# A change to a kernel

A Trainium2 kernel in raw Bass. Each change is traced through the code before it is run; then its result is given, and at the end why.

## The inputs

From the reference program:

~~~python
kernel_name = 'mk_adj_resnorm_d4_adj_r2_6f4469'
~~~

The reference program's inputs, by name, type and shape:

~~~text
x: float32 [8, 1024, 128]
adj: int32 [8, 1024, 1024]
L0_gnn_W: float32 [256, 128]
L0_gnn_b: float32 [128]
L1_gnn_W: float32 [128, 128]
L1_gnn_b: float32 [128]
L1_gnn_a: float32 [256]
L2_gnn_W: float32 [128, 128]
L2_gnn_a: float32 [256, 1]
L3_gnn_att_W: float32 [128, 128]
L3_gnn_W0: float32 [128, 128]
L3_gnn_b0: float32 [128]
L3_gnn_W1: float32 [128, 128]
L3_gnn_b1: float32 [128]
~~~

## The kernel

This version passes the check below. Parts that the changes do not touch are left out, as marked.

~~~python
import concourse.bass as bass
from concourse import mybir
from contextlib import ExitStack
F32 = mybir.dt.float32
BF16 = mybir.dt.bfloat16
F32R = mybir.dt.float32r
I32 = mybir.dt.int32
U32 = mybir.dt.uint32
ALU = mybir.AluOpType
ACT = mybir.ActivationFunctionType
AX = mybir.AxisListType
P = 128
# ... lines 13 to 15 left out
GROUP = 4
PARTS = 3
HALF = 4
# ... lines 19 to 30 left out
        self.sem = ctx.enter_context(nc.semaphore(name))
        self.per, self.unit, self.ahead = per, unit, ahead
        self.extra = 0 if first is None else first - per
    def at(self, b, k):
        extra = 0 if isinstance(b, int) and b == 0 else self.extra
        return b * (self.per * self.unit) + (k + self.ahead + extra) * self.unit
    def raised_by(self, instruction):
        return instruction.then_inc(self.sem, self.unit)
class Steps:
    def __init__(self, eng):
        self.settle = eng.drain
    def done(self, instruction):
# ... lines 43 to 64 stand in the diff
    return SAMPLES - gathered_slots(b)
def tops(b):
# ... lines 67 to 69 left out
def exists(b, ahead, graphs, in_loop):
    return in_loop or b + ahead < graphs
def build_graph_layers(nc, x, adj, w0, b0, w1, b1, a1, w2, a2, watt, w3a, b3a, w3b, b3b, out):
    B, N, C = x.shape
    T = N // P
    PAIRS = T // 2
# ... lines 76 to 78 left out
    TOP = tops(1)
# ... lines 80 to 84 left out
    with ExitStack() as ctx:
        def sb(name, shape, dt=F32):
            return ctx.enter_context(nc.sbuf_tensor(name, shape, dt))
        def ps(name, shape, dt=F32):
            return ctx.enter_context(nc.psum_tensor(name, shape, dt))
        def signal(name, per, unit=1, ahead=0, first=None):
            return Signal(ctx, nc, name, per, unit, ahead, first)
        ident = sb("ident", [P, P])
        ident_bf = sb("ident_bf", [P, P], BF16)
# ... lines 94 to 97 left out
        w0_sb = sb("w0_sb", [P, 2, P])
# ... lines 99 to 112 left out
        adj_in = sb("adj_in", [P, 2, N], I32)
        adj_bf = sb("adj_bf", [P, 2, N], BF16)
# ... lines 115 to 121 stand in the diff
        top_keys = sb("top_keys", [P, 2, TOP])
# ... lines 123 to 129 stand in the diff
        row_f = sb("row_f", [P, 2, GATHERED])
        rows = sb("rows", [P, T, GATHERED], U32)
# ... lines 132 to 136 left out
        pooled = sb("pooled", [P, T, C])
        xs = [sb(f"xs{i}", [P, T, C]) for i in range(2)]
        xt = sb("xt", [P, N])
        row_gain = sb("row_gain", [P, N])
        queries = row_gain
        work = sb("work", [P, 3, N])
# ... lines 143 to 149 stand in the diff
        bias_rest = work[0:PARTS, 2, 0:4 * P].rearrange("p (b a c) -> p b a c", b=4, a=1)
        bias_part = work[0:PARTS, 2, 4 * P:6 * P].bitcast(BF16).rearrange("p (b a c) -> p b a c", b=4, a=1)
# ... lines 152 to 156 left out
        iso_row = work[0:1, 2, :]
# ... lines 158 to 166 left out
        col_gap = sb("col_gap", [P, T])
        col_gain = sb("col_gain", [P, T])
# ... lines 169 to 183 stand in the diff
        low, high = big[:, 0:N], big[:, N:2 * N]
        low_t = low.rearrange("p (t c) -> p t c", t=T)
        high_t = high.rearrange("p (t c) -> p t c", t=T)
        heads = big[:, :].rearrange("p (t c) -> p t c", t=T)
        side_t = side[:, :].rearrange("p (t c) -> p t c", t=T)
        halves = [slice(0, 512), slice(512, 1024)]
# ... lines 190 to 202 left out
        x_loaded = [signal(f"x_loaded{i}", 1, 8) for i in range(2)]
        out_stored = signal("out_stored", 1, 16, ahead=1)
        adj_converted = signal("adj_converted", T)
# ... lines 206 to 210 left out
        rows_ready = signal("rows_ready", PAIRS)
# ... lines 212 to 215 left out
        rows_pooled = signal("rows_pooled", T)
        pooled_turned = signal("pooled_turned", 2)
        pooled_t_ready = signal("pooled_t_ready", 2)
        x_turned = signal("x_turned", 8)
        xt_ready = signal("xt_ready", 8)
# ... lines 221 to 229 stand in the diff
        row_psum = signal("row_psum", 2)
        shifts_ready = signal("shifts_ready", 2)
# ... lines 232 to 244 left out
        xw_ready = signal("xw_ready", 4)
# ... lines 246 to 251 left out
        att_heads = signal("att_heads", 4)
        att_tanh = signal("att_tanh", 4, ahead=1)
# ... lines 254 to 266 left out
        def _(sp):
            def load_adj(b, t, freed=None, count=None):
                source = adj_tiles[b, t]
                if freed is not None:
                    sp.wait_ge(freed.sem, count)
                    sp.sem_inc(loads_begun, 1)
                adj_loaded[t % 2].raised_by(sp.dma_start(adj_in[:, t % 2, :], source))
            def load_next(b, t):
                load_adj(b, t, adj_converted, adj_converted.at(b, t - 1))
            def load_x(b, slot):
                if not (isinstance(b, int) and b < 2):
                    sp.wait_ge(out_stored.sem, out_stored.at(b - 1, 0))
                sp.dma_start(xs[slot][:, :, :], x_tiles[b]).then_inc(x_loaded[slot].sem, 16)
# ... lines 280 to 290 stand in the diff
                    elif t < 2 and exists(b, 1, B, in_loop):
                        load_adj(b, t, adj_converted, adj_converted.at(b + 1, T - 1 + t))
                    else:
                        load_adj(b, t, adj_narrowed, adj_narrowed.at(b, t - 1))
# ... lines 295 to 303 stand in the diff
                load_adj(0, t)
            load_x(0, 0)
            for dst, src in loads:
                with nc.allow_non_contiguous_dma(reason="small weights"):
# ... lines 308 to 314 stand in the diff
                graph(two * 2 + 1, 1, True)
            for b in range(LOOPED, B):
                graph(b, b % 2, False)
            sp.wait_ge(out_stored.sem, out_stored.at(B, 0))
        @block.gpsimd
        def _(pool):
            nc.gpsimd.memset(ident[:, :], 0.0).then_inc(consts, 1)
# ... lines 322 to 335 left out
            steps = (count_through, 1), (count_rest, -1)
# ... lines 337 to 339 left out
            for k, (table, step) in enumerate(steps):
                nc.gpsimd.affine_select(out=table[:, :], in_=table[:, :], compare_op=ALU.is_gt, fill=0.0, base=0,
                                        pattern=[[step, P]], channel_multiplier=-step).then_inc(counting, 1)
            pool.wait_ge(counting, 4)
            for k, (table, step) in enumerate(steps):
                nc.gpsimd.affine_select(out=table[:, :], in_=table[:, :], compare_op=ALU.not_equal, fill=1.0, base=0,
                                        pattern=[[step, P]], channel_multiplier=-step).then_inc(consts, 1)
            def gather(b, t):
                if t % 2 == 0:
                    pool.wait_ge(rows_ready.sem, rows_ready.at(b, t // 2 + 1))
                if t >= RING:
                    pool.wait_ge(rows_pooled.sem, rows_pooled.at(b, t - RING + 1))
                elif not (isinstance(b, int) and b == 0):
                    before = max(range(t, T, RING))
                    pool.wait_ge(rows_pooled.sem, rows_pooled.at(b, before + 1 - T))
# ... lines 355 to 365 left out
        def _(act):
            def convert(b, slot, pair, graph, place):
                for t in (2 * pair, 2 * pair + 1):
                    act.wait_ge(adj_loaded[t % 2].sem, adj_loaded[t % 2].at(graph, place + 1))
                    adj_converted.raised_by(nc.scalar.activation(
                        adj_bf[:, t % 2, :], adj_in[:, t % 2, :], ACT.Copy,
                        accum_out=degree[slot][:, t:t + 1]))
            def narrow(b, t, place):
                act.wait_ge(adj_loaded[t % 2].sem, adj_loaded[t % 2].at(b, place + t // 2 + 1))
# ... lines 375 to 381 left out
            def take_count(b, h, j):
                act.wait_ge(count_psum.sem, count_psum.at(b, T * h + j + 1))
                if j == 0 and not (isinstance(b, int) and b == 0):
                    act.wait_ge(hot_ready.sem, hot_ready.at(b, (h - 1) * PICKED * CHUNKS))
                count_taken.raised_by(nc.scalar.copy(running[h][:, j, :], spare[:, :]))
            def feed(b, slot, layer, part, in_loop):
# ... lines 388 to 412 stand in the diff
                    act.wait_ge(xw_psum.sem, xw_psum.at(b, 2 * step + h + 1))
                    xw_ready.raised_by(nc.scalar.copy(values[:, tiles, 0:C], src[:, tiles, :]))
            def gat(b, slot, layer, in_loop):
# ... lines 416 to 428 left out
                for t in range(T):
                    if t % HALF == 0:
                        act.wait_ge(z_psum.sem, z_psum.at(b, 2 * l + t // HALF + 1))
                    last = nc.scalar.activation(values[:, t, 0:C], high_t[:, t, :], ACT.Copy,
                                                scale=values[:, t, C:C + 1])
# ... lines 434 to 438 left out
                for t in range(T):
# ... lines 440 to 442 left out
                    last = nc.scalar.activation(exp_part[:, t, :], heads[:, t, 0:C], ACT.Exp,
                                                scale=recip[:, t:t + 1])
                    if t % 4 == 3:
# ... lines 446 to 464 stand in the diff
                for t in range(T + 2):
                    if t < T:
# ... lines 467 to 474 left out
                    if t >= 2:
                        act.wait_ge(att_turned.sem, att_turned.at(b, t - 1))
                        att_t_ready.raised_by(nc.scalar.copy(probs_t[:, :, (t - 2) * P:(t - 1) * P], side_t))
# ... lines 478 to 496 stand in the diff
                    take_turned(b, b, t)
            act.wait_ge(consts, N_CONST)
            att_tanh.raised_by(nc.scalar.copy(ident_bf[:, :], ident[:, :]))
            nc.scalar.mul(ident_masked[:, :], ident[:, :], MASKED)
            nc.scalar.copy(group_key[:, :], group_key_i).then_inc(setup_done, 1)
# ... lines 502 to 509 left out
            nc.scalar.mul(neg_score_bias[:, 1:2], side[:, 256:257], 0.0).then_inc(setup_done, 1)
# ... lines 511 to 515 left out
            for j in range(T):
                take_count(0, 0, j)
# ... lines 518 to 527 stand in the diff
            for b in range(LOOPED, B):
                graph(b, b % 2, False)
        @block.tensor
        def _(pe):
            def turn_adj(b, slot, t):
                pe.wait_ge(adj_converted.sem, adj_converted.at(b, t + 1))
                if not (isinstance(b, int) and b == 0 and t == 0):
                    pe.wait_ge(adj_t_ready.sem, adj_t_ready.at(b, t))
                for j in range(T):
                    last = nc.tensor.transpose(turn[:, j, :], adj_bf[:, t % 2, j * P:(j + 1) * P], ident_bf[:, :])
                adj_turned.raised_by(last)
            def pack(b, slot, pair):
                if not (isinstance(b, int) and b == 0 and pair == 0):
                    pe.wait_ge(packed_read.sem, packed_read.at(b, pair))
                for t in (2 * pair, 2 * pair + 1):
                    pe.wait_ge(adj_t_ready.sem, adj_t_ready.at(b, t + 1))
                    for j in range(T):
                        last = nc.tensor.matmul(packed[:, t % 2, j * GP:(j + 1) * GP],
                                                adj_t[slot][:, j, t * P:(t + 1) * P], pack_w[:, :],
                                                start=True, stop=True)
                packed_ready.raised_by(last)
            def spare_counted(b, h):
                pe.wait_ge(count_taken.sem, count_taken.at(b, T * h + T))
            def spare_maxed(b, q):
                pe.wait_ge(pick_maxed.sem, pick_maxed.at(b, q + 1))
            def spare_turned(b, t):
                pe.wait_ge(adj_t_ready.sem, adj_t_ready.at(b, t + 1))
            def count(b, slot, h, j):
                if j:
                    pe.wait_ge(count_taken.sem, count_taken.at(b, T * h + j))
                    nc.tensor.matmul(spare[:, :], count_rest[:, :], adj_t[slot][:, j - 1, halves[h]], start=False,
                                     stop=False, skip_group_check=True)
                count_psum.raised_by(nc.tensor.matmul(spare[:, :], count_through[:, :], adj_t[slot][:, j, halves[h]],
                                                      start=(j == 0), stop=(j == T - 1), skip_group_check=True))
# ... lines 562 to 578 left out
            def feed(b, slot, layer, in_loop):
                ahead, pair = FEED[layer]
                if exists(b, ahead, B, in_loop):
                    feed_pair(b + ahead, (slot + ahead) % 2, pair)
            def add_bias(dst, i):
                for h in range(2):
                    nc.tensor.matmul(dst[:, HALF * h:HALF * h + HALF, :], ones_bf[:, :],
                                     bias_parts[:, i, :, :].to_broadcast([PARTS, HALF, P]),
                                     start=True, stop=False, skip_group_check=True)
            def project(dst, w, tiles, biased):
                for t in tiles:
                    last = nc.tensor.matmul(dst[:, t, :], xt[:, t * P:(t + 1) * P], w, start=not biased,
# ... lines 591 to 603 stand in the diff
                turn_x(b, slot, layer)
                for h in range(2):
                    pe.wait_ge(xt_ready.sem, xt_ready.at(b, 2 * layer + h + 1))
# ... lines 607 to 623 left out
                pe.wait_ge(col_row_read.sem, col_row_read.at(b, layer))
                if l == 0:
# ... lines 626 to 639 stand in the diff
                    if t == HALF:
                        pe.wait_ge(z_ready.sem, z_ready.at(b, layer))
                    nc.tensor.matmul(heads[:, t, 0:C + 1], iso_row[:, t * P:(t + 1) * P], value_sum[:, :],
                                     start=(t % 2 == 0), stop=False, skip_group_check=True)
                for j in range(T):
                    pe.wait_ge(gat_probs.sem, gat_probs.at(b, l * T + j + 1))
                    for t in range(T):
                        last = nc.tensor.matmul(heads[:, t, 0:C + 1], probs_t[:, j, t * P:(t + 1) * P],
                                                values[:, j, :], start=False, stop=(j == T - 1),
                                                skip_group_check=True)
                        if j == T - 1 and t % 2 == 1:
# ... lines 651 to 696 stand in the diff
                for h in range(2):
                    pe.wait_ge(xt_ready.sem, xt_ready.at(b, 6 + h + 1))
                    last = nc.tensor.matmul(high[:, halves[h]], watt_sb[:, :], xt[:, halves[h]], start=True,
# ... lines 700 to 705 left out
                pe.wait_ge(xw_ready.sem, xw_ready.at(b, 2))
# ... lines 707 to 711 left out
                for t in range(T + 2):
                    if t < T:
# ... lines 714 to 719 left out
                        for half in halves:
                            last = nc.tensor.matmul((low, high)[t % 2][:, half], ident_masked[:, :],
                                                    adj_less_1[:, t % 2, half], start=False, stop=True,
                                                    skip_group_check=True)
# ... lines 724 to 736 left out
                    if t in ATTENTION_PICKS and exists(b, 1, B, in_loop):
                        spare_maxed(b + 1, ATTENTION_PICKS[t] - 1)
                        pick(b + 1, ATTENTION_PICKS[t])
                att_heads.raised_by(first_step(0, range(4, T)))
# ... lines 741 to 772 stand in the diff
                feed_pair(0, 0, pair)
            pe.wait_ge(weights, WEIGHTS_IN)
# ... lines 775 to 798 left out
            for q in range(2 * PICKED_FIRST):
# ... lines 800 to 802 left out
                if q in FIRST_FEEDS:
                    spare_maxed(0, q)
                    feed_pair(1, 1, FIRST_FEEDS[q])
                    spare_turned(1, 2 * FIRST_FEEDS[q] + 1)
# ... lines 807 to 812 stand in the diff
            for b in range(LOOPED, B):
                graph(b, b % 2, False)
        @block.vector
        def _(dve):
            steps = Steps(dve)
            done, settle, link = steps.done, steps.settle, steps.link
# ... lines 819 to 830 left out
            def find_keys(b, slot, pair):
                two = slice(2 * pair, 2 * pair + 2)
                dve.wait_ge(packed_ready.sem, packed_ready.at(b, pair + 1))
# ... lines 834 to 844 left out
            def find_members(b, slot, pair):
# ... lines 846 to 868 left out
                if pair == PAIRS - 1:
                    dve.wait_ge(rows_ready.sem, rows_ready.at(b, PAIRS))
                    link(nc.vector.tensor_scalar(row_base[:, :], row_base[:, :], float(N), None, ALU.add))
            def pool_tile(b, slot, t):
# ... lines 873 to 875 left out
                if t == 0 and not (isinstance(b, int) and b == 0):
                    dve.wait_ge(pooled_turned.sem, pooled_turned.at(b, 0))
# ... lines 878 to 882 left out
            def side_work(b, slot, place, in_loop):
                stages = {"keys": find_keys, "members": find_members, "pool": pool_tile}
                for stage, ahead, i in SIDE[place]:
                    if exists(b, ahead, B, in_loop):
                        stages[stage](b + ahead, (slot + ahead) % 2, i)
            def split_x(b, slot):
                dve.wait_ge(x_loaded[slot].sem, x_loaded[slot].at(b, 2 - slot))
                if not (isinstance(b, int) and b == 0):
                    dve.wait_ge(hot_used.sem, hot_used.at(b, 0))
                link(nc.vector.tensor_copy(x_parts[0][:, :, :], xs[slot][:, :, :]))
                x_split.raised_by(nc.vector.tensor_tensor(x_parts[1][:, :, :], xs[slot][:, :, :],
                                                          x_parts[0][:, :, :].bitcast(F32), ALU.subtract))
            def make_hot(b, q):
                h, s = divmod(q, picked_slots(b))
                per = T // CHUNKS
                for c in range(CHUNKS):
                    dve.wait_ge(count_taken.sem, count_taken.at(b, T * h + per * (c + 1)))
                    if q or not (isinstance(b, int) and b == 0):
                        dve.wait_ge(hot_used.sem, hot_used.at(b, CHUNKS * (q - 1) + c + 1))
                    hot_ready.raised_by(nc.vector.tensor_scalar(
                        hot[c][:, :, :], running[h][:, per * c:per * (c + 1), :],
                        float(2 * (gathered_slots(b) + s) + 1), None, ALU.is_equal))
            def max_pick(b, q):
                h, s = divmod(q, picked_slots(b))
                settle()
                dve.wait_ge(hot_used.sem, hot_used.at(b, CHUNKS * (q + 1)))
                if s == 0:
                    pick_maxed.raised_by(nc.vector.tensor_copy(best_t[:, halves[h]], spare[:, :]))
# ... lines 911 to 920 stand in the diff
                settle()
                link(nc.vector.tensor_scalar(spread[:, :], moments[:, :, 1], EPS, None, ALU.add))
                link(nc.vector.tensor_scalar(guess[:, :], spread[:, :].bitcast(I32), 1, None,
# ... lines 924 to 926 left out
                for _ in range(3):
                    link(nc.vector.tensor_tensor(error[:, :], rstd[:, :], rstd[:, :], ALU.mult))
                    link(nc.vector.scalar_tensor_tensor(out=error[:, :], in0=error[:, :], scalar=-0.5,
# ... lines 930 to 950 stand in the diff
                col_row_read.raised_by(nc.vector.tensor_reduce(top_score[:, 1:2], high, AX.X, ALU.max))
                dve.wait_ge(row_psum.sem, row_psum.at(b, layer))
# ... lines 953 to 965 left out
                dve.wait_ge(row_gain_ready.sem, row_gain_ready.at(b, layer))
                for j in range(T):
# ... lines 968 to 976 stand in the diff
                    gat_recip.raised_by(nc.vector.reciprocal(recip[:, t:t + 2], heads[:, t:t + 2, C]))
                for h in range(2):
                    tiles = slice(4 * h, 4 * h + 4)
# ... lines 980 to 983 left out
                    link(nc.vector.scalar_tensor_tensor(out=xs[slot][:, tiles, :], in0=exp_part[:, tiles, :],
                                                        scalar=1.0, in1=xs[slot][:, tiles, :],
# ... lines 986 to 1010 stand in the diff
                        dve.wait_ge(logits_psum.sem, logits_psum.at(b, t + 1))
                        row_max.raised_by(nc.vector.tensor_reduce(neg_max[:, t:t + 1], (low, high)[t % 2], AX.X,
                                                                  ALU.max, negate=True))
                    if t >= 1:
# ... lines 1015 to 1018 left out
                        diag_ready.raised_by(nc.vector.tensor_scalar(
                            recip_diag[:, (t + 1) % 2, :], ident[:, :], recip[:, t - 1:t], None, ALU.mult))
# ... lines 1021 to 1045 stand in the diff
            for pair in range(2):
                find_keys(0, 0, pair)
                find_members(0, 0, pair)
# ... lines 1049 to 1072 left out
            for q in range(1, 2 * PICKED_FIRST + 1):
                if q < 2 * PICKED_FIRST:
                    make_hot(0, q)
# ... lines 1076 to 1088 stand in the diff
            for b in range(LOOPED, B):
                graph(b, b % 2, False)
# ... lines 1091 to 1107 left out
~~~

## The check

Each version is built for the chip and then run in the instruction-level simulator with its race detector on. The run must end, and the outputs must be finite and agree with the reference within bounds. A version can fail by a data race, a semaphore race, a deadlock, NaN or inf, wrong values, a read of memory that it has not written, or a refusal by the build. The simulator fills memory that was never written with NaN and refuses most reads of bytes that still belong to an earlier tile.

## Change 1, to the kernel above

~~~diff
--- before.py
+++ after.py
@@ -43,22 +43,24 @@
         pass
     def link(self, instruction):
         self.settle()
-FIRST_TILES = 12
+FIRST_TILES = 14
 FIRST_POOL = {3: 0, 7: 1, 11: 2, 15: 3, 19: 4, 23: 5}
-FIRST_LISTS = 16
-FIRST_FEEDS = {13: 0, 17: 1}
-ATTENTION_PICKS = {2: 4, 4: 5, 6: 6}
-FEED_PLACE = {0: 0, 1: 1, 2: 2, 3: 7}
+FIRST_LISTS = {13: (0, 0), 14: (1, 0), 17: (0, 1), 20: (1, 1)}
+FIRST_FEEDS = {11: 0, 15: 1, 19: 2}
+ATTENTION_PICKS = {1: 3, 2: 4, 3: 5, 4: 6, 5: 7, 6: 8}
 FEED = {0: (1, 2), 1: (1, 3), 2: (2, 0), 3: (2, 1)}
-SIDE = {"layer 0": [("keys", 1, 1)],
-        "gat 1": [("members", 1, 1)],
-        "gat 1 heads": [("keys", 1, 2), ("pool", 1, 0)],
+FEED_PLACE = {1: 0, 2: 1, 3: 6, 0: 7}
+SIDE = {"gat 1": [],
+        "gat 1 heads": [("pool", 1, 0), ("keys", 1, 2)],
         "gat 2": [("members", 1, 2)],
         "gat 2 heads": [("keys", 1, 3), ("pool", 1, 1)],
         "attention": [("members", 1, 3), ("pool", 1, 2)],
-        "steps": [("pool", 1, 3), ("keys", 2, 0), ("members", 2, 0), ("pool", 1, 4)],
-        "last step": [("pool", 1, 5)],
-        "end": [("pool", 1, 6), ("pool", 1, 7)]}
+        "tile 1": [("pool", 1, 3)],
+        "tile 4": [("pool", 1, 4)],
+        "tile 7": [("pool", 1, 5)],
+        "steps": [("keys", 2, 0), ("members", 2, 0), ("pool", 1, 6)],
+        "last step": [("pool", 1, 7)],
+        "end": [("keys", 2, 1), ("members", 2, 1)]}
 def gathered_slots(b):
     return GATHERED_FIRST if isinstance(b, int) and b == 0 else GATHERED
 def picked_slots(b):
@@ -115,7 +117,7 @@
         adj_less_1 = sb("adj_less_1", [P, 2, N], BF16)
         adj_t = [sb(f"adj_t{i}", [P, T, N], BF16) for i in range(2)]
         degree = [sb(f"degree{i}", [P, T]) for i in range(2)]
-        isolated = [sb(f"isolated{i}", [P, T]) for i in range(2)]
+        isolated = [sb(f"isolated{i}", [P, T], BF16) for i in range(2)]
         connected = [sb(f"connected{i}", [P, T]) for i in range(2)]
         pool_floor = [sb(f"pool_floor{i}", [P, T]) for i in range(2)]
         keys = sb("keys", [P, 2, G])
@@ -123,7 +125,7 @@
         top_int = sb("top_int", [P, 2, TOP], I32)
         top_base = sb("top_base", [P, 2, TOP], I32)
         top_bit = sb("top_bit", [P, GROUP, 2, TOP], I32)
-        members = sb("members", [P, 2, GROUP, TOP])
+        members = keys[:, :, 0:GROUP * TOP].rearrange("p i (g k) -> p i g k", g=GROUP)
         top_members = sb("top_members", [P, 2, TOP])
         missing = sb("missing", [P, 2, GATHERED])
         row_base = sb("row_base", [P, 1])
@@ -143,7 +145,7 @@
         relu_part = work[:, 0, :].rearrange("p (t c) -> p t c", t=T)
         exp_part = work[:, 1, :].rearrange("p (t c) -> p t c", t=T)
         probs_t = sb("probs_t", [P, T, N])
-        pooled_t = probs_t[:, 0, :]
+        pooled_t = row_gain
         bias_in = work[0:PARTS, 1, P:P + 4 * P].rearrange("p (b a c) -> p b a c", b=4, a=1)
         gat_w = [probs_t[:, 0, 0:P], gat_w1[:, :]]
         gat_wt = [gat_wt0[:, :], probs_t[:, 0, P:2 * P]]
@@ -169,15 +171,12 @@
         recip = sb("recip", [P, T])
         neg_max = sb("neg_max", [P, T])
         row_sum = sb("row_sum", [P, T])
-        stats = sb("stats", [P, T, 6])
-        moments = sb("moments", [P, T, 2])
-        rstd = sb("rstd", [P, T])
-        spread = sb("spread", [P, T])
-        guess = sb("guess", [P, T], I32)
-        error = sb("error", [P, T])
-        offset = sb("offset", [P, T])
+        sums = [tuple(sb(f"{name}{i}", [P, T] + more, dt) for name, more, dt in (
+            ("stats", [6], F32), ("moments", [2], F32), ("rstd", [], F32), ("spread", [], F32), ("guess", [], I32),
+            ("error", [], F32), ("offset", [], F32))) for i in range(2)]
         spare = ps("spare", [P, 512])
         turn = spare[:, :].bitcast(BF16).rearrange("p (j n) -> p j n", j=T)
+        iso_turn = spare[0:1, :].bitcast(BF16)
         packed = ps("packed", [P, 2, G])
         big = ps("big", [P, 4 * 512])
         side = ps("side", [P, N])
@@ -221,9 +220,12 @@
         sage_psum = signal("sage_psum", 2)
         iso_turned = signal("iso_turned", 1)
         iso_ready = signal("iso_ready", 1)
-        norm_scale = signal("norm_scale", 4)
-        x_normed = signal("x_normed", 4, ahead=1)
-        x_normed2 = signal("x_normed2", 4)
+        norm_scale = signal("norm_scale", 3)
+        x_normed = signal("x_normed", 3)
+        x_normed2 = signal("x_normed2", 3)
+        last_scale = signal("last_scale", 1)
+        last_normed = signal("last_normed", 1)
+        last_normed2 = signal("last_normed2", 1)
         cols_psum = signal("cols_psum", 2)
         col_row_psum = signal("col_row_psum", 2)
         col_row_read = signal("col_row_read", 2)
@@ -280,11 +282,9 @@
             def graph(b, slot, in_loop):
                 if exists(b, 1, B, in_loop):
                     load_x(b + 1, 1 - slot)
-                    for t in range(6, T):
-                        load_next(b + 1, t)
                 if exists(b, 2, B, in_loop):
                     for t in range(2):
-                        load_next(b + 2, t)
+                        load_adj(b + 2, t, adj_converted, adj_converted.at(b + 1, T - 1 + t))
                 for t in range(T):
                     if t < 2 and exists(b, 2, B, in_loop):
                         load_adj(b, t, adj_converted, adj_converted.at(b + 2, t + 1))
@@ -295,9 +295,9 @@
                 if exists(b, 2, B, in_loop):
                     for t in range(2, 4):
                         load_adj(b + 2, t, adj_narrowed, adj_narrowed.at(b, t + 5))
-                    for t in range(4, 6):
+                    for t in range(4, T):
                         load_next(b + 2, t)
-                sp.wait_ge(x_normed2.sem, x_normed2.at(b, 4))
+                sp.wait_ge(last_normed2.sem, last_normed2.at(b, 1))
                 out_stored.raised_by(sp.dma_start(out_tiles[b], xs[slot][:, :, :]))
             sp.sem_inc(out_stored.sem, out_stored.unit)
             for t in range(2):
@@ -308,7 +308,7 @@
                     sp.dma_start(dst, src).then_inc(weights, 16)
             for t in range(2, T):
                 load_next(0, t)
-            for t in range(6):
+            for t in range(T):
                 load_next(1, t)
             with sp.Fori(0, LOOPED // 2) as two:
                 graph(two * 2, 0, True)
@@ -388,25 +388,28 @@
                 ahead, pair = FEED[layer]
                 if exists(b, ahead, B, in_loop):
                     if part == 0:
-                        convert(b + ahead, (slot + ahead) % 2, pair, b, FEED_PLACE[layer])
+                        convert(b + ahead, (slot + ahead) % 2, pair, b - 1 if layer == 0 else b, FEED_PLACE[layer])
                     else:
                         for t in (2 * pair, 2 * pair + 1):
                             take_turned(b + ahead, (slot + ahead) % 2, t)
             def take_xt(b, layer):
-                if layer == 0 and not (isinstance(b, int) and b == 0):
-                    act.wait_ge(x_normed.sem, x_normed.at(b, 0))
+                if layer == 1 and not (isinstance(b, int) and b == 0):
+                    act.wait_ge(last_normed.sem, last_normed.at(b, 0))
+                src = side if layer == 0 else low
                 for h in range(2):
                     act.wait_ge(x_turned.sem, x_turned.at(b, 2 * layer + h + 1))
-                    xt_ready.raised_by(nc.scalar.activation(xt[:, halves[h]], low[:, halves[h]], ACT.Copy,
+                    xt_ready.raised_by(nc.scalar.activation(xt[:, halves[h]], src[:, halves[h]], ACT.Copy,
                                                             accum_out=x_sum[:, h:h + 1]))
             def norm_half(b, slot, layer):
-                act.wait_ge(norm_scale.sem, norm_scale.at(b, layer + 1))
+                rstd, offset = sums[layer == 3][2], sums[layer == 3][6]
+                scale = last_scale if layer == 3 else norm_scale
+                act.wait_ge(scale.sem, scale.at(b, 1 if layer == 3 else layer + 1))
                 for t in range(T // 2, T):
                     if layer == 3 and t == T - 1:
-                        act.wait_ge(x_normed.sem, x_normed.at(b, 4))
+                        act.wait_ge(last_normed.sem, last_normed.at(b, 1))
                     last = nc.scalar.activation(xs[slot][:, t, :], xs[slot][:, t, :], ACT.Identity,
                                                 scale=rstd[:, t:t + 1], bias=offset[:, t:t + 1])
-                x_normed2.raised_by(last)
+                (last_normed2 if layer == 3 else x_normed2).raised_by(last)
             def take_xw(b, step, src):
                 for h in range(2):
                     tiles = slice(HALF * h, HALF * h + HALF)
@@ -446,19 +449,17 @@
                         elu_ready.raised_by(last)
                 feed(b, slot, layer, 1, in_loop)
                 norm_half(b, slot, layer)
-            def graph(b, slot, in_loop):
+            def sage(b):
                 take_xt(b, 0)
                 act.wait_ge(iso_turned.sem, iso_turned.at(b, 1))
-                iso_ready.raised_by(nc.scalar.copy(iso_row[:, :], side[0:1, :]))
-                feed(b, slot, 0, 0, in_loop)
-                feed(b, slot, 0, 1, in_loop)
-                norm_half(b, slot, 0)
+                iso_ready.raised_by(nc.scalar.copy(iso_row[:, :], iso_turn))
+            def graph(b, slot, in_loop):
                 gat(b, slot, 1, in_loop)
                 gat(b, slot, 2, in_loop)
                 take_xt(b, 3)
                 act.wait_ge(q_psum.sem, q_psum.at(b, 1))
                 q_ready.raised_by(nc.scalar.mul(queries[:, :], high, float(C) ** -0.5))
-                place = 3 if exists(b, 2, B, in_loop) else 2 if exists(b, 1, B, in_loop) else -2
+                place = 2 if exists(b, 2, B, in_loop) else 1 if exists(b, 1, B, in_loop) else -3
                 for t in range(2):
                     narrow(b, t, place)
                 take_xw(b, 0, low_t)
@@ -478,19 +479,26 @@
                 for h in range(2):
                     act.wait_ge(att_heads.sem, att_heads.at(b, h + 1))
                     att_tanh.raised_by(nc.scalar.activation(xt[:, halves[h]], low[:, halves[h]], ACT.Tanh))
+                feed(b, slot, 3, 0, in_loop)
+                feed(b, slot, 3, 1, in_loop)
                 take_xw(b, 1, high_t)
-                feed(b, slot, 3, 0, in_loop)
+                if exists(b, 1, B, in_loop):
+                    sage(b + 1)
+                if exists(b, 2, B, in_loop):
+                    feed(b + 1, 1 - slot, 0, 0, in_loop)
+                    feed(b + 1, 1 - slot, 0, 1, in_loop)
                 act.wait_ge(att_tanh.sem, att_tanh.at(b, 2))
                 act.wait_ge(xw_ready.sem, xw_ready.at(b, 4))
                 for h in range(2):
                     tiles = slice(HALF * h, HALF * h + HALF)
+                    if exists(b, 2, B, in_loop):
+                        for j in range(HALF * h, HALF * h + HALF):
+                            take_count(b + 2, 0, j)
+                    if h == 1 and exists(b, 1, B, in_loop):
+                        norm_half(b + 1, 1 - slot, 0)
                     act.wait_ge(att_heads.sem, att_heads.at(b, 2 + h + 1))
                     att_tanh.raised_by(nc.scalar.activation(head[:, tiles, :], low_t[:, tiles, :], ACT.Tanh))
-                feed(b, slot, 3, 1, in_loop)
                 norm_half(b, slot, 3)
-                if exists(b, 2, B, in_loop):
-                    for j in range(T):
-                        take_count(b + 2, 0, j)
             def first_feed(b, pair):
                 convert(b, b, pair, 0, b * T // 2 + pair - FIRST_TILES // 2)
                 for t in (2 * pair, 2 * pair + 1):
@@ -518,10 +526,12 @@
             first_feed(0, 3)
             for j in range(T):
                 take_count(0, 1, j)
-            first_feed(1, 0)
-            first_feed(1, 1)
+            for pair in range(3):
+                first_feed(1, pair)
             for j in range(T):
                 take_count(1, 0, j)
+            sage(0)
+            norm_half(0, 0, 0)
             with act.Fori(0, LOOPED // 2) as two:
                 graph(two * 2, 0, True)
                 graph(two * 2 + 1, 1, True)
@@ -591,13 +601,38 @@
                                             stop=True, skip_group_check=True)
                 return last
             def turn_x(b, slot, layer):
+                dst = side if layer == 0 else low
+                if layer == 1 and not (isinstance(b, int) and b == 0):
+                    pe.wait_ge(att_tanh.sem, att_tanh.at(b, 0))
                 for h in range(2):
                     if layer:
                         half_normed = (x_normed, x_normed2)[h]
                         pe.wait_ge(half_normed.sem, half_normed.at(b, layer))
                     for t in range(HALF * h, HALF * h + HALF):
-                        last = nc.tensor.transpose(low[:, t * P:(t + 1) * P], xs[slot][:, t, :], ident[:, :])
+                        last = nc.tensor.transpose(dst[:, t * P:(t + 1) * P], xs[slot][:, t, :], ident[:, :])
                     x_turned.raised_by(last)
+            def sage(b, slot):
+                pe.wait_ge(x_loaded[slot].sem, x_loaded[slot].at(b, 2 - slot))
+                turn_x(b, slot, 0)
+                pe.wait_ge(rows_ready.sem, rows_ready.at(b, PAIRS))
+                for t in range(T):
+                    last = nc.tensor.transpose(iso_turn[:, t * P:(t + 1) * P], isolated[slot][:, t:t + 1],
+                                               ident_bf[:, :])
+                iso_turned.raised_by(last)
+                add_bias(high_t, 0)
+                pe.wait_ge(xt_ready.sem, xt_ready.at(b, 2))
+                project(high_t, w0_sb[:, 0, :], range(T), True)
+                for h in range(2):
+                    pe.wait_ge(rows_pooled.sem, rows_pooled.at(b, 4 * h + 4))
+                    for t in range(HALF * h, HALF * h + HALF):
+                        last = nc.tensor.transpose(side[:, t * P:(t + 1) * P], pooled[:, t, :], ident[:, :])
+                    pooled_turned.raised_by(last)
+                for h in range(2):
+                    pe.wait_ge(pooled_t_ready.sem, pooled_t_ready.at(b, h + 1))
+                    for t in range(HALF * h, HALF * h + HALF):
+                        last = nc.tensor.matmul(high_t[:, t, :], pooled_t[:, t * P:(t + 1) * P], w0_sb[:, 1, :],
+                                                start=False, stop=True, skip_group_check=True)
+                    sage_psum.raised_by(last)
             def gat(b, slot, layer, in_loop):
                 l = layer - 1
                 w = gat_wt[0] if l == 0 else gat_w[1]
@@ -626,14 +661,10 @@
                     add_bias(high_t, 1)
                 z_psum.raised_by(project(high_t, w, range(HALF), l == 0))
                 z_psum.raised_by(project(high_t, w, range(HALF, T), l == 0))
-                if exists(b, 1, B, in_loop):
-                    if layer == 1:
-                        spare_turned(b + 1, 5)
-                        pick(b + 1, 0)
-                    else:
-                        spare_maxed(b + 1, 1)
-                        pick(b + 1, 2)
-                        spare_maxed(b + 1, 2)
+                if layer == 2 and exists(b, 1, B, in_loop):
+                    spare_maxed(b + 1, 0)
+                    pick(b + 1, 1)
+                    spare_maxed(b + 1, 1)
                 pe.wait_ge(row_gain_ready.sem, row_gain_ready.at(b, layer))
                 pe.wait_ge(sum_ready.sem, sum_ready.at(b, layer))
                 for t in range(T):
@@ -651,46 +682,18 @@
                             gat_heads.raised_by(last)
                     if layer == 2 and exists(b, 1, B, in_loop):
                         count(b + 1, 1 - slot, 1, j)
-                if layer == 1:
-                    if exists(b, 1, B, in_loop):
-                        spare_maxed(b + 1, 0)
-                        feed(b, slot, layer, in_loop)
-                        spare_turned(b + 1, T - 1)
-                        pick(b + 1, 1)
+                if layer == 1 and exists(b, 1, B, in_loop):
+                    spare_counted(b + 1, 0)
+                    feed(b, slot, layer, in_loop)
+                    spare_turned(b + 1, T - 1)
+                    pick(b + 1, 0)
                 elif exists(b, 1, B, in_loop):
                     spare_counted(b + 1, 1)
-                    feed(b, slot, layer, in_loop)
                     if exists(b, 2, B, in_loop):
+                        feed(b, slot, layer, in_loop)
                         spare_turned(b + 2, 1)
-                    pick(b + 1, 3)
+                    pick(b + 1, 2)
             def graph(b, slot, in_loop):
-                pe.wait_ge(x_loaded[slot].sem, x_loaded[slot].at(b, 2 - slot))
-                if not (isinstance(b, int) and b == 0):
-                    pe.wait_ge(att_tanh.sem, att_tanh.at(b, 0))
-                turn_x(b, slot, 0)
-                pe.wait_ge(rows_ready.sem, rows_ready.at(b, PAIRS))
-                for t in range(T):
-                    last = nc.tensor.transpose(side[0:1, t * P:(t + 1) * P], isolated[slot][:, t:t + 1],
-                                               ident[:, :])
-                iso_turned.raised_by(last)
-                pe.wait_ge(xt_ready.sem, xt_ready.at(b, 2))
-                add_bias(low_t, 0)
-                project(low_t, w0_sb[:, 0, :], range(T), True)
-                for h in range(2):
-                    tiles = range(4 * h, 4 * h + 4)
-                    pe.wait_ge(rows_pooled.sem, rows_pooled.at(b, 4 * h + 4))
-                    for t in tiles:
-                        last = nc.tensor.transpose(high[:, t * P:(t + 1) * P], pooled[:, t, :], ident[:, :])
-                    pooled_turned.raised_by(last)
-                    pe.wait_ge(pooled_t_ready.sem, pooled_t_ready.at(b, h + 1))
-                    for t in tiles:
-                        last = nc.tensor.matmul(low_t[:, t, :], pooled_t[:, t * P:(t + 1) * P], w0_sb[:, 1, :],
-                                                start=False, stop=True, skip_group_check=True)
-                    sage_psum.raised_by(last)
-                if exists(b, 1, B, in_loop):
-                    spare_counted(b + 1, 0)
-                    feed(b, slot, 0, in_loop)
-                pe.wait_ge(iso_ready.sem, iso_ready.at(b, 1))
                 gat(b, slot, 1, in_loop)
                 gat(b, slot, 2, in_loop)
                 turn_x(b, slot, 3)
@@ -741,32 +744,34 @@
                 pe.wait_ge(att_t_ready.sem, att_t_ready.at(b, T))
                 att_heads.raised_by(first_step(1, range(T)))
                 if exists(b, 1, B, in_loop):
-                    spare_maxed(b + 1, 6)
-                    pick(b + 1, 7)
+                    spare_maxed(b + 1, 8)
+                    pick(b + 1, 9)
+                    spare_maxed(b + 1, 9)
+                feed(b, slot, 3, in_loop)
                 add_bias(high_t, 3)
                 for h in range(2):
                     pe.wait_ge(att_tanh.sem, att_tanh.at(b, h + 1))
                     xw_psum.raised_by(project(high_t, w3_sb[1][:, :], range(HALF * h, HALF * h + HALF), True))
+                pe.wait_ge(xw_ready.sem, xw_ready.at(b, 4))
+                if exists(b, 2, B, in_loop):
+                    spare_turned(b + 2, 3)
                 if exists(b, 1, B, in_loop):
-                    spare_maxed(b + 1, 7)
-                    pick(b + 1, 8)
-                pe.wait_ge(xw_ready.sem, xw_ready.at(b, 4))
+                    sage(b + 1, 1 - slot)
+                if exists(b, 2, B, in_loop):
+                    pe.wait_ge(iso_ready.sem, iso_ready.at(b + 1, 1))
+                    for t in (4, 5):
+                        turn_adj(b + 2, slot, t)
+                    spare_turned(b + 2, 5)
                 for t in range(T):
                     for m in range(T):
                         last = nc.tensor.matmul(low_t[:, t, :], probs_t[:, m, t * P:(t + 1) * P], values[:, m, 0:C],
                                                 start=(m == 0), stop=(m == T - 1))
                     if t % HALF == HALF - 1:
                         att_heads.raised_by(last)
-                if exists(b, 1, B, in_loop):
-                    spare_maxed(b + 1, 8)
-                    feed(b, slot, 3, in_loop)
                     if exists(b, 2, B, in_loop):
-                        spare_turned(b + 2, 3)
-                    pick(b + 1, 9)
-                    if exists(b, 2, B, in_loop):
-                        spare_maxed(b + 1, 9)
-                        for j in range(T):
-                            count(b + 2, slot, 0, j)
+                        count(b + 2, slot, 0, t)
+                if exists(b, 2, B, in_loop):
+                    pack(b + 2, slot, 2)
             pe.wait_ge(consts, N_CONST)
             pe.wait_ge(setup_done, 1)
             for pair in range(3):
@@ -807,6 +812,9 @@
             spare_maxed(0, 2 * PICKED_FIRST - 1)
             for j in range(T):
                 count(1, 1, 0, j)
+            spare_counted(1, 0)
+            sage(0, 0)
+            pe.wait_ge(iso_ready.sem, iso_ready.at(0, 1))
             with pe.Fori(0, LOOPED // 2) as two:
                 graph(two * 2, 0, True)
                 graph(two * 2 + 1, 1, True)
@@ -911,10 +919,13 @@
                 else:
                     pick_maxed.raised_by(nc.vector.tensor_tensor(best_t[:, halves[h]], best_t[:, halves[h]],
                                                                  spare[:, :], ALU.max))
-            def half_stats(slot, h):
+            def half_stats(slot, h, last=False):
+                stats = sums[last][0]
                 for t in range(HALF * h, HALF * h + HALF):
                     done(nc.vector.bn_stats(stats[:, t, :], xs[slot][:, t, :]))
-            def layer_norm(slot):
+            def layer_norm(slot, last=False):
+                stats, moments, rstd, spread, guess, error, offset = sums[last]
+                scale, normed = (last_scale, last_normed) if last else (norm_scale, x_normed)
                 settle()
                 for t in range(T):
                     done(nc.vector.bn_aggr(moments[:, t, :], stats[:, t, :]))
@@ -930,21 +941,18 @@
                                                         in1=spread[:, :], op0=ALU.mult, op1=ALU.mult))
                     link(nc.vector.scalar_tensor_tensor(out=rstd[:, :], in0=error[:, :], scalar=1.5,
                                                         in1=rstd[:, :], op0=ALU.add, op1=ALU.mult))
-                norm_scale.raised_by(nc.vector.scalar_tensor_tensor(
+                scale.raised_by(nc.vector.scalar_tensor_tensor(
                     out=offset[:, :], in0=moments[:, :, 0], scalar=-1.0, in1=rstd[:, :],
                     op0=ALU.mult, op1=ALU.mult))
                 for t in range(T // 2):
-                    last = nc.vector.tensor_scalar(xs[slot][:, t, :], xs[slot][:, t, :], moments[:, t, 0:1],
-                                                   rstd[:, t:t + 1], ALU.subtract, ALU.mult)
-                x_normed.raised_by(last)
+                    end = nc.vector.tensor_scalar(xs[slot][:, t, :], xs[slot][:, t, :], moments[:, t, 0:1],
+                                                  rstd[:, t:t + 1], ALU.subtract, ALU.mult)
+                normed.raised_by(end)
             def gat(b, slot, layer, in_loop):
                 picks = exists(b, 1, B, in_loop)
-                if picks and layer == 1:
-                    split_x(b + 1, 1 - slot)
-                    make_hot(b + 1, 0)
-                elif picks:
-                    max_pick(b + 1, 1)
-                    make_hot(b + 1, 2)
+                if picks and layer == 2:
+                    max_pick(b + 1, 0)
+                    make_hot(b + 1, 1)
                 side_work(b, slot, f"gat {layer}", in_loop)
                 l = layer - 1
                 dve.wait_ge(col_row_psum.sem, col_row_psum.at(b, layer))
@@ -968,9 +976,12 @@
                     gat_probs.raised_by(nc.vector.scalar_tensor_tensor(
                         out=probs_t[:, j, :], in0=row_gain[:, :], scalar=col_gain[:, j:j + 1],
                         in1=adj_t[slot][:, j, :], op0=ALU.max, op1=ALU.mult))
-                if picks:
-                    max_pick(b + 1, 2 * layer - 2)
-                    make_hot(b + 1, 2 * layer - 1)
+                if picks and layer == 1:
+                    split_x(b + 1, 1 - slot)
+                    make_hot(b + 1, 0)
+                elif picks:
+                    max_pick(b + 1, 1)
+                    make_hot(b + 1, 2)
                 side_work(b, slot, f"gat {layer} heads", in_loop)
                 for t in range(0, T, 2):
                     dve.wait_ge(gat_heads.sem, gat_heads.at(b, (l * T + t) // 2 + 1))
@@ -986,25 +997,26 @@
                                                         op0=ALU.min, op1=ALU.add))
                     half_stats(slot, h)
                 layer_norm(slot)
-            def graph(b, slot, in_loop):
+            def sage(b, slot):
                 flat = xs[slot][:, :, :].rearrange("p t c -> p (t c)")
-                side_work(b, slot, "layer 0", in_loop)
                 for h in range(2):
                     dve.wait_ge(pooled_turned.sem, pooled_turned.at(b, h + 1))
-                    pooled_t_ready.raised_by(nc.vector.tensor_tensor(pooled_t[:, halves[h]], high[:, halves[h]],
+                    pooled_t_ready.raised_by(nc.vector.tensor_tensor(pooled_t[:, halves[h]], side[:, halves[h]],
                                                                      best_t[:, halves[h]], ALU.max))
                 for h in range(2):
                     dve.wait_ge(sage_psum.sem, sage_psum.at(b, h + 1))
-                    link(nc.vector.scalar_tensor_tensor(out=flat[:, halves[h]], in0=low[:, halves[h]], scalar=0.0,
+                    link(nc.vector.scalar_tensor_tensor(out=flat[:, halves[h]], in0=high[:, halves[h]], scalar=0.0,
                                                         in1=flat[:, halves[h]], op0=ALU.max, op1=ALU.add))
                     half_stats(slot, h)
                 layer_norm(slot)
+            def graph(b, slot, in_loop):
+                flat = xs[slot][:, :, :].rearrange("p t c -> p (t c)")
                 gat(b, slot, 1, in_loop)
                 gat(b, slot, 2, in_loop)
                 picks = exists(b, 1, B, in_loop)
                 if picks:
-                    max_pick(b + 1, 3)
-                    make_hot(b + 1, 4)
+                    max_pick(b + 1, 2)
+                    make_hot(b + 1, 3)
                 side_work(b, slot, "attention", in_loop)
                 for t in range(T + 1):
                     if t < T:
@@ -1021,25 +1033,23 @@
                     if picks and t - 1 in ATTENTION_PICKS:
                         max_pick(b + 1, ATTENTION_PICKS[t - 1])
                         make_hot(b + 1, ATTENTION_PICKS[t - 1] + 1)
+                    if f"tile {t}" in SIDE:
+                        side_work(b, slot, f"tile {t}", in_loop)
                 side_work(b, slot, "steps", in_loop)
                 if picks:
-                    max_pick(b + 1, 7)
-                    make_hot(b + 1, 8)
+                    max_pick(b + 1, 9)
                 side_work(b, slot, "last step", in_loop)
                 if picks:
-                    max_pick(b + 1, 8)
-                    make_hot(b + 1, 9)
+                    sage(b + 1, 1 - slot)
                 for h in range(2):
                     dve.wait_ge(att_tanh.sem, att_tanh.at(b, 2 + h + 1))
                     link(nc.vector.tensor_tensor(
                         flat[:, halves[h]], flat[:, halves[h]],
                         head[:, HALF * h:HALF * h + HALF, :].rearrange("p t c -> p (t c)"), ALU.add))
-                    half_stats(slot, h)
-                layer_norm(slot)
-                if picks:
-                    max_pick(b + 1, 9)
+                    half_stats(slot, h, True)
+                layer_norm(slot, True)
                 side_work(b, slot, "end", in_loop)
-            x_normed.raised_by(nc.vector.memset(row_base[:, :], 0.0))
+            nc.vector.memset(row_base[:, :], 0.0)
             dve.wait_ge(consts, N_CONST)
             settle()
             dve.wait_ge(setup_done, 1)
@@ -1076,13 +1086,13 @@
                 max_pick(0, q - 1)
                 if q in FIRST_POOL:
                     pool_tile(0, 0, FIRST_POOL[q])
-                if q == FIRST_LISTS:
-                    find_keys(1, 1, 0)
-                elif q == FIRST_LISTS + 1:
-                    find_members(1, 1, 0)
+                if q in FIRST_LISTS:
+                    stage, pair = FIRST_LISTS[q]
+                    (find_keys, find_members)[stage](1, 1, pair)
             for t in range(len(FIRST_POOL), T):
                 pool_tile(0, 0, t)
             dve.wait_ge(setup_done, 3)
+            sage(0, 0)
             with dve.Fori(0, LOOPED // 2) as two:
                 graph(two * 2, 0, True)
                 graph(two * 2 + 1, 1, True)
~~~

### Trace

1. The hunks, in order.
   - Schedule tables: FIRST_TILES becomes 14, plus FIRST_LISTS, FIRST_FEEDS, ATTENTION_PICKS, FEED_PLACE and SIDE.
   - `isolated` becomes BF16, and `members` becomes a view of `keys`.
   - `pooled_t` moves from probs_t to `row_gain`.
   - Statistics are doubled in `sums`, and `iso_turn` is a bf16 view of `spare`.
   - norm_scale, x_normed and x_normed2 go to 3 per graph, and three `last_*` signals are new.
   - SP: the load order and the wait for the output store.
   - ACT: take_xt, norm_half, a new sage, a new tail, and the preamble.
   - PE: turn_x, a new sage(b+1) in graph b's tail, moved picks, feeds and counts, and the preamble.
   - DVE: layer_norm, moved picks, a new sage, the tail, and the preamble.

2. Adjacency load counts. `first_feed` uses `b*T//2 + pair - FIRST_TILES//2`, so its first wait must mean load 1 and the signal's lead is 7 (the declaration is left out). Per parity, the preamble loads 4+4=8.
   - Graph b's base is 8b+7. Layer 1 at place 0 wants 8b+8, tiles 6 and 7 of b+1.
   - Layer 2 at place 1 wants 8b+9, the first loads of SP's graph.
   - Narrowing at place 2 wants 8b+10 to 8b+13, and layer 3 at place 6 wants 8b+14.
   - Layer 0 is called as `feed(b + 1, ...)` with graph `b - 1`, so it wants 8b+15. The next graph's layer 1 then wants 8b+16.
   - At b=B-2 narrowing starts at 8b+9 (place 1) and ends at 8b+12. At B-1 the next load is 8(B-1)+5, and place -3 gives 7-3+1=5.
   All agree.

3. Buffer reuse in adj_in. Tile (b+2,0) waits for `adj_converted.at(b + 1, T - 1)`, which is 8(b+1)+7: tile 6 converted. Tile 1 waits for one more. `load_next(b+2,6)` waits for conversion 5 of b+2, done by the layer 0 feed in graph b's tail. That feed does not need out_stored, so SP reaches its store.

4. Is adj_bf or adj_t overwritten early? ACT runs convert, then take_turned, for pair 1 and then for pair 2. The tail writes adj_t[slot] columns of tiles 4 and 5, while `count(b + 2, slot, 0, t)` reads halves[0], tiles 0 to 3. Graph b's last use of adj_t[slot] is gat 2. Closed.

5. Spare bank in the tail: `spare_maxed(b + 1, 9)`, turns of tiles 2 and 3, `spare_turned(b + 2, 3)`, iso transposes, `iso_ready` wait, turns 4 and 5, `spare_turned(b + 2, 5)`, counts. The next graph waits `spare_counted(b + 1, 0)` before its feed. At b=B-2 nothing writes spare afterwards. There PE does not wait on iso_ready before reading iso_row, but `att_tanh.at(b, 0)` in turn_x comes from ACT instructions after the iso copy. The Trainium skill's PSUM page calls the ScalarE queue strict FIFO, and the tanh's completion follows the copy's.

6. The iso transpose: input bf16 [128,1], identity bf16, output bf16 [1,128]. The Trainium skill's PSUM page says 2-byte transposes write pairs into aligned words; each run here has 128 elements from a multiple of 256 bytes. Eight runs fill exactly 2 KiB. ScalarE may read bf16 from PSUM. The writer of `isolated` is left out; a 0/1 flag would be exact in bf16.

7. Side and high in sage(b+1). Side was last read by ACT, covered by `att_t_ready.at(b, T)`. The pooled transposes overwrite side after `xt_ready.at(b, 2)`. High was last read by take_xw, covered by `xw_ready.at(b, 4)`. DVE reads half 0 of each while PE writes half 1, a different bank. `pooled_t_ready` orders DVE's side reads before sage_psum, and x_normed orders its high reads before gat 1. Bias opens each high bank, later matmuls use start=False.

8. Low is used by the second head step while sage runs in high. Layer 1's turn_x waits for att_tanh.at(b,0)=4b+1, meaning all four tanhs of b-1 plus the setup one.

9. `pooled_t` in row_gain: queries of graph b were last read by logits matmuls, earlier on PE than pooled_turned. The pooled matmuls finish before sage_psum, so gat 1 cannot overwrite them early.

10. Does sage read best_t without a drain after max_pick 9? PE passed `spare_maxed(b + 1, 9)` before raising pooled_turned, and DVE waits on pooled_turned. The preamble has `spare_maxed(0, 2 * PICKED_FIRST - 1)`. Ordered.

11. Pick chain. DVE: hot 0 (gat 1), max 0/hot 1, max 1/hot 2, max 2/hot 3, then in attention max 3/hot 4 through max 8/hot 9, last max 9. PE: picks 0; 1; 2; 3 to 8 at t=1 to 6; 9. At PE t=2, pick 4 needs hot 4 from DVE's t=2 pass, which needs logits 3 (raised before the pick) and ACT's row 1. At t=6, pick 8 needs hot 8 from DVE's t=6 pass, likewise. No cycle.

12. Packed bank. Pack (b+2,0) needs keys (b+1,3), in "gat 2 heads". Pack (b+2,1) needs keys (b+2,0), in "steps", before max 9. Pack (b+2,2) is PE's last work and needs keys (b+2,1) in "end", whose tanh inputs PE has already released. Pack (b+1,3) needs keys (b+1,2), in "gat 1 heads" before DVE waits for heads. In the preamble, packs at q=11, 15, 19 pair with keys at 13 and 17. No cycle.

13. Tail progress. ACT takes counts 0 to 3, all issued by PE by t=3, then needs att_heads 3; counts 4 to 7 follow. norm_half(b+1,0) needs only DVE's sage, which waits on no later ACT work. DVE then waits for tanh 4. It ends.

14. Norm signals. turn_x waits 3b+layer for layers 1, 2, 3. The store waits last_normed2 b+1, and norm_half's last tile waits last_normed b+1, covering both halves. ACT's reads of set 0 `rstd` finish before x_normed2, which PE passes before the next layer's heads. Set 1 is ordered by ACT's next-graph tanh.

15. `members` over `keys`: every keys stage is followed by its own members stage before the next keys. Whether the left-out find_members reads keys after writing members cannot be seen. Rows of (b+2, pairs 0 and 1) overwrite tiles already pooled.

16. Is iso_row, written before head of graph b, destroyed by head? The address of head is left out. The moved `last_normed` wait stands before gat 1's writes to work 0 and 1, which fits head lying there. It does not prove it, and nothing printed shows an overlap.

17. Weighing: no printed line gives a failure. The riskiest new access is the iso transpose into spare amid feeds, closed by `pe.wait_ge(iso_ready.sem, iso_ready.at(b + 1, 1))`. The residual risk is in the unseen aliases of work and keys. A pass is forecast.

Verdict before the run: it passes the check (chance of passing: 77 in 100).

### Result

The version passed the check. It also gave the right result on a Trainium2 chip.

## Why change 1 passed

A near version failed with a data race:

~~~text
PsumBankConflict: PSUM bank conflict (core 0): PE WRITE(big) and the earlier Activation READ(big) both use PSUM bank 2, partitions 0-31, and nothing orders them: the earlier instruction is Activation instruction #1063 and engine PE is only synchronized with Activation instructions through #1061.
Prior Instruction I-2517 : ACT Activation wait:S[att_heads]>=27 out=[dt.float32@xt_set:[[1024, 128], [1, 512]]] in=[dt.float32@big_set:[[2048, 128], [1, 512]], 0, 1, 0] func=ActivationFunctionType.Tanh  update:S[att_tanh]++1
[cut]
~~~

From that version to this one:

~~~diff
--- before.py
+++ after.py
@@ -603,4 +603,6 @@
             def turn_x(b, slot, layer):
                 dst = side if layer == 0 else low
+                if layer == 1 and not (isinstance(b, int) and b == 0):
+                    pe.wait_ge(att_tanh.sem, att_tanh.at(b, 0))
                 for h in range(2):
                     if layer:
~~~

The place most easily broken is `low`. In the tail, ACT's last tanhs still read it, while `sage` of the next graph works in `side` and `high`. The next PE writes to `low` are layer 1's transposes. `pe.wait_ge(att_tanh.sem, att_tanh.at(b, 0))`, value 4b+1, holds them until all four tanhs of graph b-1 are done.

The near version lacks exactly those two lines. Its tanh waits for `att_heads` 27 = 4·6+3, the first half of the second head step of graph 6. PE's write is likely graph 7's first transpose into `low`; the message does not name that instruction. The restored wait would be 29.

`x_normed` does not replace it: DVE raises it in `sage(b + 1, ...)`, before waiting for those tanhs. When graph b+2 exists, other waits cover them: `count_taken` covers the first tanh, and `pack(b + 2, slot, 2)` waits for keys that DVE reads in "end", after both. The report at graph 6 fits B = 8, where graph 6 lacks both.

Before the change, the same wait stood at the start of PE's `graph`. The Trainium skill's PSUM page states the rule: TensorE writing and ScalarE reading one bank and quadrant at once is a collision. The near version on a chip: not run.

The trace in hindsight. The forecast was right, and step 8 decided it with 4b+1. Step 17 named the iso transpose as "The riskiest new access"; the near version shows `low` at layer 1 was at least as exposed, with one wait to hold it when b+2 does not exist.

Step 16 guessed that the moved wait "fits head lying there", in `work`. The message prints that tanh's output as `xt_set`, so `head` lies in `xt` and does not overlap `iso_row`; its doubt is closed.

Steps 2, 6, 15 and 16 rested on left-out lines. The pass settles the `members` over `keys` doubt for the simulator run and for the result on the chip. The recounted numbers stand.

To carry over. When a stage moves into the previous graph's tail and its old entry wait is dropped, find the next PE write to each PSUM bank the tail still reads, and check its wait in the last graphs too, where optional work that also orders the engines is absent.
